# A change to a kernel

A Trainium2 kernel in Tile for eight cores. Each change is traced through the code before it is run; then its result is given, and at the end why.

## The inputs

From the reference program:

~~~python
kernel_name = 'mk_adaln_d1_jaxref_r2_8aa7f7'
_drawn_inputs = setup_float32
def setup_float32(seed: int=0):
    np.random.seed(seed)
    _w = jnp.asarray
    def _L0_attn_setup():
        import jax, jax.numpy as jnp
        import numpy as np
        B, S, E, H = (2, 1024, 1024, 16)
        D = E // H
        key = jax.random.key(0)
        ks = jax.random.split(key, 5)
        scale = 0.02
        return {'x': jax.random.normal(ks[0], (B, S, E), dtype=jnp.float32), 'Wq': jax.random.normal(ks[1], (E, E), dtype=jnp.float32) * scale, 'Wk': jax.random.normal(ks[2], (E, E), dtype=jnp.float32) * scale, 'Wv': jax.random.normal(ks[3], (E, E), dtype=jnp.float32) * scale, 'Wo': jax.random.normal(ks[4], (E, E), dtype=jnp.float32) * scale, 'bo': jnp.zeros((E,), dtype=jnp.float32)}
    _L0_attn_in = _L0_attn_setup()
    def _L0_ffn_setup():
        import jax, jax.numpy as jnp
        import numpy as np
        K = 2
        SCALING = 16.0 / 16.0
        key = jax.random.key(0)
        ks = jax.random.split(key, 7)
        B, T, D, O, E, R = (2, 2048, 1024, 1024, 8, 16)
        return {'x': jax.random.normal(ks[0], (B, T, D), dtype=jnp.float32), 'W': jax.random.normal(ks[1], (O, D), dtype=jnp.float32) * (1.0 / np.sqrt(D)), 'b': jax.random.normal(ks[2], (O,), dtype=jnp.float32) * 0.02, 'lora_A': jax.random.normal(ks[3], (E, R, D), dtype=jnp.float32) * (1.0 / np.sqrt(D)), 'lora_B': jax.random.normal(ks[4], (E, O, R), dtype=jnp.float32) * 0.02, 'gate_w': jax.random.normal(ks[5], (E, D), dtype=jnp.float32) * 0.02, 'gate_b': jax.random.normal(ks[6], (E,), dtype=jnp.float32) * 0.02}
    _L0_ffn_in = _L0_ffn_setup()
    _L0_c = _w((lambda *s: np.random.randn(*s).astype(np.float32) * 0.05)(4, 1024))
    _L0_wmod = _w((lambda *s: np.random.randn(*s).astype(np.float32) * 0.05)(1024, 6 * 1024) * 1024 ** (-0.5))
    _d = {'L0_attn_x': _L0_attn_in['x'], 'L0_attn_Wq': _L0_attn_in['Wq'], 'L0_attn_Wk': _L0_attn_in['Wk'], 'L0_attn_Wv': _L0_attn_in['Wv'], 'L0_attn_Wo': _L0_attn_in['Wo'], 'L0_attn_bo': _L0_attn_in['bo'], 'L0_ffn_W': _L0_ffn_in['W'], 'L0_ffn_b': _L0_ffn_in['b'], 'L0_ffn_lora_A': _L0_ffn_in['lora_A'], 'L0_ffn_lora_B': _L0_ffn_in['lora_B'], 'L0_ffn_gate_w': _L0_ffn_in['gate_w'], 'L0_ffn_gate_b': _L0_ffn_in['gate_b'], 'L0_c': _L0_c, 'L0_wmod': _L0_wmod}
    _x0 = _d['L0_attn_x']
    _d['L0_attn_x'] = jax.random.normal(jax.random.fold_in(jax.random.key(0), 1), (4, 1024, 1024), dtype=_x0.dtype)
    del _x0
    return _d
def setup_float32(seed=0):
    import zlib
    import numpy as np
    out = dict(_drawn_inputs(seed))
    spreads = {'L0_attn_bo': (0.0, 1.046)}
    factors = {'L0_attn_Wq': 8.0,
     'L0_attn_Wk': 8.0,
     'L0_attn_Wv': 5.798,
     'L0_attn_Wo': 5.807,
     'L0_ffn_b': 37.982,
     'L0_ffn_lora_A': 4.06,
     'L0_ffn_lora_B': 4.047,
     'L0_ffn_gate_w': 4.643,
     'L0_ffn_gate_b': 43.445}
    for name, (base, spread) in spreads.items():
        noise = np.random.default_rng([zlib.crc32(name.encode()), seed]).standard_normal(out[name].shape)
        drawn = base * np.exp(spread * noise) if base else spread * noise
        out[name] = jnp.asarray(drawn.astype(out[name].dtype))
    for name, factor in factors.items():
        out[name] = (out[name] * factor).astype(out[name].dtype)
    return out
def setup_inputs():
    return {k: jnp.asarray(v).astype(jnp.bfloat16) for k, v in setup_float32(0).items()}
~~~

## The kernel

This version passes the check below. Parts that the changes do not touch are left out, as marked.

~~~python
import concourse.bass as bass
import concourse.tile as tile
from concourse import mybir
from concourse.libnrt import (
    PhysicalAddress,
    TRN2_NUM_CORES_PER_NODE,
    get_dma_mask_from_physical,
    logical_to_physical_core_id,
)
from concourse.kernels.custom_comms.operand import DstId, remote_transfer
BF = mybir.dt.bfloat16
HF = mybir.dt.float16
F32 = mybir.dt.float32
ALU = mybir.AluOpType
ACTF = mybir.ActivationFunctionType
AX = mybir.AxisListType
ENG = mybir.EngineType
GROUPS = [list(range(8))]
BATCH = ("core_a", "core_b")
def input_shard_spec():
    return {
        "L0_attn_x": (BATCH, None, None),
        "L0_attn_Wq": ("hbm", None),
        "L0_attn_Wk": ("hbm", None),
        "L0_attn_Wv": ("hbm", None),
    }
def _arm_addr(arm, rank):
    lg = arm.logical % TRN2_NUM_CORES_PER_NODE
    return logical_to_physical_core_id(
        lg - lg % 8 + rank, arm.node_id_4 & 1, trn_type="TRN2"
    )
def p2p(tc, tcc, plan, idle=None):
    for arm in tc.SwitchCoreId([ENG.Pool], n=2 * TRN2_NUM_CORES_PER_NODE):
        lg = arm.logical % TRN2_NUM_CORES_PER_NODE
        rank = lg % 8
        me = logical_to_physical_core_id(lg, arm.node_id_4 & 1, trn_type="TRN2")
        taken, transfers = 0, []
        for dst, src_ap, dst_ap, sem, n in plan(rank):
            pd = _arm_addr(arm, dst)
            free = get_dma_mask_from_physical(me, pd) & ~taken
            eng = [e for e in range(16) if free >> e & 1][:n]
            assert len(eng) == n
            mask = sum(1 << e for e in eng)
            taken |= mask
            pa = PhysicalAddress.from_phys(pd)
            transfers.append(
                remote_transfer(
                    dst_ids=[DstId(rid=pa.rid, pnc=pa.pnc)],
                    dma_engine_mask=mask,
                    remote_sem=sem.sem,
                    src=src_ap,
                    dst=dst_ap,
                )
            )
        if transfers:
            tcc.remote_dma_fused(transfers)
        else:
            tcc.wait_entry_barrier(synchronizes=[idle])
def kernel(tc, ins, outs):
    nc = tc.nc
    x = ins["L0_attn_x"]
    Wq, Wk, Wv, Wo = (ins["L0_attn_" + n] for n in ("Wq", "Wk", "Wv", "Wo"))
    bo, W, bf = ins["L0_attn_bo"], ins["L0_ffn_W"], ins["L0_ffn_b"]
# ... lines 64 to 67 left out
    V, S, G, T = nc.vector, nc.scalar, nc.gpsimd, nc.tensor
# ... lines 69 to 71 left out
    def open_pool(p):
        o = p.__enter__()
        stack.append(p)
        return o
    def close_pool(n=1):
        for _ in range(n):
            stack.pop().__exit__(None, None, None)
    P = open_pool(tc.sbuf_pool(name="P", bufs=1))
    S.preload_act_table_set("natural_log_exp_and_others")
    eps_t = P.tile([128, 1], F32, name="eps_t")
    V.memset(eps_t[:], 1e-5)
    one_t = P.tile([128, 1], F32, name="one_t")
    V.memset(one_t[:], 1.0)
    Q = open_pool(tc.sbuf_pool(name="Q", bufs=1))
    H = open_pool(tc.sbuf_pool(name="H", bufs=1))
    A = open_pool(tc.sbuf_pool(name="A", bufs=1))
    psM = open_pool(tc.psum_pool(name="psM", bufs=4))
    psX = open_pool(tc.psum_pool(name="psX", bufs=4))
    def ps_m(shape, dt, name):
        return psM.tile(shape, dt, name=name, tag="mm")
    xall = Q.tile([128, 8, 1024], BF, name="xall", offset=0)
    xh = Q.tile([128, 8, 1024], HF, name="xh", offset=16384)
    c_sb = P.tile([32, 128], BF, name="c_sb")
# ... lines 95 to 97 left out
    for j in range(2):
        wm1.append(P.tile([128, 4, 256], BF, name="wm1", tag="nat", bufs=8))
# ... lines 100 to 103 left out
    def nat(src, name, shape=(128, 1024), pool=None):
        t = (pool or P).tile(list(shape), BF, name=name, tag="nat", bufs=8)
        dmas.append(nc.sync.dma_start(out=t[:], in_=src))
        return t
    for i in range(8):
        nc.sync.dma_start(out=xall[:, i, :], in_=x[0, i * 128 : (i + 1) * 128, :])
    wqk, wm2 = {}, []
    def load_weights():
        first = len(dmas)
# ... lines 113 to 119 left out
        for d in dmas[first:]:
            tc.add_manual_dep(
# ... lines 122 to 125 left out
    ident = P.tile([128, 128], BF, name="ident")
    identf = P.tile([128, 128], F32, name="identf")
# ... lines 128 to 133 left out
    identh = P.tile([128, 128], HF, name="identh")
    G.tensor_copy(out=identh[:], in_=identf[:])
    cmask = P.tile([128, 128], F32, name="cmask")
# ... lines 137 to 141 left out
    cmaskT = P.tile([128, 128], F32, name="cmaskT")
# ... lines 143 to 147 left out
    iota8 = P.tile([128, 8], F32, name="iota8")
    for i in range(8):
        G.memset(iota8[:, i : i + 1], float(i))
    sc_e = P.tile([32, 128], F32, name="sc_e")
    sc_b = P.tile([32, 3, 128], BF, name="sc_b")
    scT = P.tile([128, 8, 3, 4], BF, name="scT")
    def silu():
        S.activation(sc_e[:], c_sb[:], ACTF.Exp, scale=-1.0)
        V.tensor_scalar_add(sc_e[:], sc_e[:], 1.0)
        V.reciprocal(sc_e[:], sc_e[:])
        G.tensor_tensor(out=sc_e[:], in0=sc_e[:], in1=c_sb[:], op=ALU.mult)
        for w in range(3):
            G.tensor_copy(out=sc_b[:, w, :], in_=sc_e[:])
            if w < 2:
                G.tensor_tensor(out=sc_e[:], in0=sc_e[:], in1=sc_b[:, w, :], op=ALU.subtract)
        scT_ps = ps_m([128, 3, 32], BF, "scT_ps")
        for w in range(3):
            T.transpose(scT_ps[:, w, :], sc_b[:, w, :], ident[0:32, 0:32])
        S.copy(out=scT[:], in_=scT_ps[:].rearrange("p w (b k) -> p k w b", b=4))
    modR1 = P.tile([128, 8, 2], F32, name="modR1")
    modR2 = P.tile([128, 8, 4], F32, name="modR2")
    def modulation(wm, nt, modR, name, psum):
# ... lines 170 to 178 left out
        ms = P.tile([128, nt, 4], F32, name=name + "_s")
        V.tensor_copy(out=ms[:], in_=pm[:, :, 2, :])
        V.tensor_tensor(out=ms[:], in0=pm[:, :, 1, :], in1=ms[:], op=ALU.add)
        mo = P.tile([128, 8, nt], F32, name=name + "_o")
# ... lines 183 to 193 left out
    WqT = H.tile([128, 8, 512], BF, name="WqT")
    WkT = H.tile([128, 8, 512], BF, name="WkT")
    WvT = H.tile([128, 8, 512], BF, name="WvT")
    hT = H.tile([128, 8, 1024], HF, name="hT")
    def transpose_rows(src, dst, o, psum, eng):
        pt = psum([128, 8, 128], BF, "pt")
        for kt in range(8):
            T.transpose(pt[:, kt, :], src[:, kt * 128 : (kt + 1) * 128], ident[:])
        if eng is S:
            S.copy(out=dst[:, :, o * 128 : (o + 1) * 128], in_=pt[:])
        else:
            eng.tensor_copy(out=dst[:, :, o * 128 : (o + 1) * 128], in_=pt[:])
    def rsqrt(o, var):
        S.activation(o, var, ACTF.Ln, bias=eps_t[:, 0:1])
        S.activation(o, o, ACTF.Exp, scale=-0.5)
    def ln_stats(xt, pool):
        st = pool.tile([128, 2, 6], F32, name="st", tag="st", bufs=3)
        for u in range(2):
            V.bn_stats(out=st[:, u, :], in_=xt[:, u * 512 : (u + 1) * 512])
        mv = pool.tile([128, 2], F32, name="mv", tag="mv", bufs=3)
        V.bn_aggr(out=mv[:], in_=st[:])
        rs = pool.tile([128, 1], F32, name="rs", tag="rs", bufs=3)
        rsqrt(rs[:], mv[:, 1:2])
        return mv, rs
    def ln_apply(xt, xn, mv, rs, pool, eng):
        if eng is S:
            nb = pool.tile([128, 1], F32, name="nb", tag="nb", bufs=3)
# ... lines 221 to 230 left out
    sc_a = P.tile([128, 8], F32, name="sc_a")
    def transpose_x(hf, who):
        for e2 in range(4):
            pt = psX.tile([128, 2, 4, 128], HF, name="ptx", tag="x")
            for u in range(2):
                et = e2 * 2 + u
                for i in range(4):
                    T.transpose(
                        pt[:, u, i, :], xh[:, hf * 4 + i, et * 128 : (et + 1) * 128], identh[:]
                    )
            for u in range(2):
                et = e2 * 2 + u
                o_ap = hT[:, et, hf * 512 : (hf + 1) * 512]
                i_ap = pt[:, u, :, :].rearrange("p i t -> p (i t)")
                if who[e2] == "V":
                    V.tensor_scalar(
                        out=o_ap, in0=i_ap, scalar1=sc_a[:, et : et + 1],
                        scalar2=mod1[:, et : et + 1], op0=ALU.mult, op1=ALU.add,
                    )
                else:
                    S.activation(
                        o_ap, i_ap, ACTF.Identity, bias=mod1[:, et : et + 1],
                        scale=sc_a[:, et : et + 1],
                    )
    rs8 = P.tile([128, 8], F32, name="rs8")
    mv8 = P.tile([128, 8, 2], F32, name="mv8")
    def stats_v(i):
        st = P.tile([128, 2, 6], F32, name="st", tag="st", bufs=8)
        for u in range(2):
            V.bn_stats(out=st[:, u, :], in_=xall[:, i, u * 512 : (u + 1) * 512])
        V.bn_aggr(out=mv8[:, i, :], in_=st[:])
    def stats_s(i):
        sm = P.tile([128, 2], F32, name="sm", tag="sm", bufs=4)
        S.activation(xh[:, i, :], xall[:, i, :], ACTF.Identity, scale=1.0 / 1024, accum_out=mv8[:, i, 0:1])
        S.mul(out=sm[:, 0:1], in_=mv8[:, i, 0:1], mul=-1.0)
        S.activation(xh[:, i, :], xall[:, i, :], ACTF.Square, bias=sm[:, 0:1], accum_out=sm[:, 1:2])
        S.mul(out=mv8[:, i, 1:2], in_=sm[:, 1:2], mul=1.0 / 1024)
    def rstd(hf):
        sl = slice(hf * 4, hf * 4 + 4)
        rsqrt(rs8[:, sl], mv8[:, sl, 1])
    nb8 = P.tile([128, 8], F32, name="nb8")
    def apply_g(i):
        G.tensor_scalar(
            out=nb8[:, i : i + 1], in0=mv8[:, i, 0:1], scalar1=rs8[:, i : i + 1], scalar2=-1.0,
            op0=ALU.mult, op1=ALU.mult,
        )
        G.tensor_scalar(
            out=xh[:, i, :], in0=xall[:, i, :], scalar1=rs8[:, i : i + 1], scalar2=nb8[:, i : i + 1],
            op0=ALU.mult, op1=ALU.add,
        )
    def apply_v(i):
        V.tensor_scalar(
            out=xh[:, i, :], in0=xall[:, i, :], scalar1=mv8[:, i, 0:1], scalar2=rs8[:, i : i + 1],
            op0=ALU.subtract, op1=ALU.mult,
        )
    sc_f = P.tile([128, 8], F32, name="sc_f")
    gates = {}
    def mod_late():
        mod2 = modulation(lambda kt: wm2[kt // 2][:, kt % 2, :], 4, modR2, "mod2", ps_m)
        gates["m"] = mod2
    def mod_late_vecs():
        mod2 = gates["m"]
        G.tensor_scalar_add(sc_f[:], mod2[:, 16:24], 1.0)
        for c, name in ((0, "g_a"), (3, "g_f")):
            m = mod2[:, c * 8 : (c + 1) * 8]
            g = P.tile([128, 8], F32, name=name)
            s = P.tile([128, 8], F32, name=name + "s")
            G.tensor_scalar(out=s[:], in0=m, scalar1=0.0, scalar2=2.0, op0=ALU.is_ge, op1=ALU.mult)
            G.tensor_scalar_add(s[:], s[:], -1.0)
            G.tensor_tensor(out=g[:], in0=s[:], in1=m, op=ALU.mult)
            G.tensor_scalar_max(g[:], g[:], 0.25)
            G.tensor_tensor(out=g[:], in0=g[:], in1=s[:], op=ALU.mult)
            gates[name] = g
    Vt = A.tile([128, 8, 8, 65], HF, name="Vt")
    mx = A.tile([128, 4, 2, 8], F32, name="mx")
    ctxT = P.tile([128, 4, 1024], HF, name="ctxT")
    ctxall = P.tile([128, 8, 512], HF, name="ctxall")
    qk2 = {}
    ka_t = [A.tile([65, 2, 1024], HF, name=f"ka{i}") for i in range(3)]
    qa_t = [A.tile([65, 2, 1024], HF, name=f"qa{i}") for i in range(3)]
    units = []
    def place(lst, a, b):
        tot = float(sum(c for c, _ in lst))
        acc = 0.0
        for c, f in lst:
            units.append((a + (b - a) * acc / tot, len(units), f))
            acc += c
    def proj_qk(hp):
        res = []
        for n in range(2):
            for nm, WT_, aug in (("q", WqT, qa_t), ("k", WkT, ka_t)):
                st = {}
                def first(nm=nm, WT_=WT_, n=n, st=st):
                    if n == 0:
                        qk2[nm, hp] = A.tile([128, 1024], HF, name=nm + "p", tag=nm + "p", bufs=2)
                    st["ps"] = ps_m([128, 512], F32, "mm")
                    mms(nm, WT_, n, st, 0)
                def mms(nm, WT_, n, st, k0):
                    for kt in range(k0, k0 + 4):
                        T.matmul(
                            st["ps"][:], lhsT=WT_[:, kt, hp * 128 : (hp + 1) * 128],
                            rhs=hT[:, kt, n * 512 : (n + 1) * 512],
                            start=(kt == 0), stop=(kt == 7),
                        )
                def second(nm=nm, WT_=WT_, n=n, st=st, aug=aug):
                    mms(nm, WT_, n, st, 4)
                    t = qk2[nm, hp]
                    sl = t[:, n * 512 : (n + 1) * 512]
                    if nm == "q":
                        S.mul(out=sl, in_=st["ps"][:], mul=0.125)
                    else:
                        S.copy(out=sl, in_=st["ps"][:])
                    if n == 1:
                        for u in range(2):
                            nc.sync.dma_start(
                                out=aug[hp % 3][0:64, u, :], in_=t[u * 64 : (u + 1) * 64, :]
                            )
                res += [(2048, first), (2048, second)]
        return res
    def proj_v():
        res = []
        for i in range(8):
            st = {}
            def mms(k0, i, st):
                for kt in range(k0, k0 + 4):
                    T.matmul(
                        st["ps"][:], lhsT=hT[:, kt, i * 128 : (i + 1) * 128],
                        rhs=WvT[:, kt, :], start=(kt == 0), stop=(kt == 7),
                    )
            def first(i=i, st=st):
                st["ps"] = ps_m([128, 512], F32, "mm")
                mms(0, i, st)
            def second(i=i, st=st):
                mms(4, i, st)
                S.copy(out=Vt[:, i, :, 0:64], in_=st["ps"][:].rearrange("p (h d) -> p h d", h=8))
            res += [(2048, first), (2048, second)]
        return res
    def pass1(hp):
        def unit(rows):
            q, k = qk2["q", hp], qk2["k", hp]
            ps = psA.tile([128, 2, 1024], F32, name="p1", tag="p1")
            c0, spans = 0, []
            for i in rows:
                n = 128 * (i + 1)
                d = 0
                while d < n:
                    w = min(n - d, 512 - (c0 + d) % 512)
                    for u in range(2):
                        T.matmul(
                            ps[:, u, c0 + d : c0 + d + w],
                            lhsT=q[u * 64 : (u + 1) * 64, i * 128 : (i + 1) * 128],
                            rhs=k[u * 64 : (u + 1) * 64, d : d + w], start=True, stop=True,
                        )
                    d += w
                spans.append((i, c0, c0 + n))
                c0 += n
            for i, a, b in spans:
                dg = ps[:, :, b - 128 : b]
                V.tensor_tensor(
                    out=dg, in0=dg, in1=cmask[:].unsqueeze(1).broadcast_to([128, 2, 128]), op=ALU.add
                )
            for i, a, b in spans:
                V.tensor_reduce(out=mx[:, hp, :, i], in_=ps[:, :, a:b], axis=AX.X, op=ALU.max)
        return [
            (128 * sum(i + 1 for i in rows), lambda rows=rows: unit(rows))
            for rows in ((7,), (6, 0), (5, 1), (4, 2), (3,))
        ] + [(1, lambda: neg_max(hp))]
    nmbs = {}
    def neg_max(hp):
        nmbs[hp] = A.tile([128, 16], HF, name="nmb", tag="nmb", bufs=2)
        V.tensor_scalar_mul(nmbs[hp][:], mx[:, hp].rearrange("p u i -> p (u i)"), -1.0 / 64)
    def max_rows(hp):
        nmb = nmbs[hp]
        pm = ps_m([16, 128], HF, "pm")
        T.transpose(pm[:], nmb[:], identh[:])
        mr = A.tile([16, 128], HF, name="mr", tag="mr", bufs=2)
        V.tensor_copy(out=mr[:], in_=pm[:])
        for u in range(2):
            nc.sync.dma_start(
                out=qa_t[hp % 3][64:65, u, :].rearrange("o (i t) -> o i t", i=8),
                in_=mr[u * 8 : (u + 1) * 8, :],
            )
    OFF = [1024]
    for j in range(8):
        OFF.append(OFF[-1] + 1024 - 128 * (j + 1))
    PTs, ctxs = {}, {}
    def scores(h):
        hp, u = h // 2, h % 2
        qa, ka = qa_t[hp % 3], ka_t[hp % 3]
        dms = {}
        def diag(j4):
            if j4 == 0:
                PTs[h] = A.tile([128, OFF[8]], BF, name="PT", tag="PT", bufs=2)
            ps = ps_m([128, 512], F32, "p2")
            for jj in range(4):
                sl = slice((j4 * 4 + jj) * 128, (j4 * 4 + jj + 1) * 128)
                T.matmul(
                    ps[:, jj * 128 : (jj + 1) * 128], lhsT=ka[:, u, sl], rhs=qa[:, u, sl],
                    start=True, stop=True,
                )
            dm = dms[j4] = A.tile([128, 4, 128], F32, name="dm", tag="dm", bufs=2)
            dv = dm[:].rearrange("p j t -> p (j t)")
            S.copy(out=dv, in_=ps[:])
            G.tensor_tensor(
                out=dm[:], in0=dm[:], in1=cmaskT[:].unsqueeze(1).broadcast_to([128, 4, 128]), op=ALU.add,
            )
        def diag_exp(j4):
            S.activation(
                PTs[h][:, j4 * 512 : (j4 + 1) * 512], dms[j4][:].rearrange("p j t -> p (j t)"), ACTF.Exp
            )
        def off(b):
            ps = ps_m([128, 512], F32, "p2")
            lo = 1024 + b * 512
            for j in range(8):
                s, e = max(lo, OFF[j]), min(lo + 512, OFF[j + 1])
                if s < e:
                    q0 = 128 * (j + 1) + s - OFF[j]
                    T.matmul(
                        ps[:, s - lo : e - lo], lhsT=ka[:, u, j * 128 : (j + 1) * 128],
                        rhs=qa[:, u, q0 : q0 + e - s], start=True, stop=True,
                    )
            S.activation(PTs[h][:, lo : lo + 512], ps[:], ACTF.Exp)
        offs = [(512, lambda b=b: off(b)) for b in range(7)]
        dg = [(512, lambda: diag(0)), (512, lambda: diag(1))]
        ex = [(1, lambda: diag_exp(0)), (1, lambda: diag_exp(1))]
        return dg[:1] + offs[:2] + dg[1:] + offs[2:4] + ex[:1] + offs[4:] + ex[1:]
    def values(h):
        hp, u = h // 2, h % 2
        def half_(hf):
            if u == 0 and hf == 0:
                ctxs[hp] = A.tile([128, 8, 128], HF, name="ctx", tag="ctx", bufs=2)
            PT, ctx = PTs[h], ctxs[hp]
            av = ps_m([128, 4, 65], F32, "av")
            for ii in range(4):
                i = hf * 4 + ii
                for j in range(i + 1):
                    o0 = OFF[j] + (i - j - 1) * 128 if j < i else j * 128
                    T.matmul(
                        av[:, ii, :], lhsT=PT[:, o0 : o0 + 128], rhs=Vt[:, j, h, :],
                        start=(j == 0), stop=(j == i),
                    )
            rc = A.tile([128, 4], F32, name="rc", tag="rc", bufs=3)
            V.reciprocal(rc[:], av[:, :, 64])
            V.tensor_tensor(
                out=ctx[:, hf * 4 : hf * 4 + 4, u * 64 : (u + 1) * 64],
                in0=av[:, :, 0:64], in1=rc[:].unsqueeze(2).broadcast_to([128, 4, 64]),
                op=ALU.mult,
            )
        return [(650, lambda: half_(0)), (1690, lambda: half_(1))]
    cx = {}
    def open_ctx():
        cx["cm"] = tc.collective(replica_groups=GROUPS, shared_outs=[ctxall[:]], sems=4, stream="ctx")
        cx["cc"] = cx["cm"].__enter__()
    def send_ctx(hp):
        pt = ps_m([128, 8, 128], HF, "ptc")
        for i in range(8):
            T.transpose(pt[:, i, :], ctxs[hp][:, i, :], identh[:])
        V.tensor_copy(out=ctxT[:, hp, :], in_=pt[:].rearrange("p i t -> p (i t)"))
        def plan(rank):
            g = rank % 2
            return [
                (rank - g + d, ctxT[:, hp, d * 512 : (d + 1) * 512], ctxall[:, 4 * g + hp, :], cx["cc"].sems[hp], 8)
                for d in range(2)
            ]
        p2p(tc, cx["cc"], plan)
        cx["cc"].wait_inc(cx["cc"].sems[hp], 16, acquire=[ctxall[:, hp, :], ctxall[:, 4 + hp, :]])
    def big_weight(src, dst, g):
        def one(o):
            t = nat(src[o * 128 : (o + 1) * 128, :], "wb")
            G.tensor_scalar(
                out=t[:], in0=t[:], scalar1=gates[g][:, o : o + 1], scalar2=1.0, op0=ALU.mult, op1=ALU.mult
            )
            transpose_rows(t, late[dst], o, ps_m, S if src is Wo else V)
        return [(1024, lambda o=o: one(o)) for o in range(8)]
    late = {}
    def ones():
        G.memset(Vt[:, :, :, 64:65], 1.0)
        for t in ka_t:
            G.memset(t[64:65, :, :], 64.0)
    def open_late():
        late["WoT"] = Q.tile([128, 8, 1024], BF, name="WoT", offset=0)
        late["WT"] = Q.tile([128, 8, 1024], BF, name="WT", offset=16384)
    AT = P.tile([128, 8, 136], BF, name="AT")
    lBT = P.tile([128, 1024], BF, name="lBT")
    gbb = P.tile([128, 2, 1024], F32, name="gbb")
    bcf = P.tile([128, 2, 8], F32, name="bcf")
    bch = P.tile([128, 2, 2, 8], BF, name="bch")
    gbc = P.tile([128, 8], F32, name="gbc")
    x1 = P.tile([128, 4, 1024], F32, name="x1")
    def bias_rows(u):
        brow = P.tile([8, 128], BF, name="brow", tag="brow", bufs=2)
        nc.sync.dma_start(out=brow[:], in_=(bo, bf)[u][:].rearrange("(k p) -> k p", p=128))
        pb = ps_m([128, 8], BF, "pb")
        T.transpose(pb[:], brow[:], ident[0:8, 0:8])
        V.tensor_tensor(out=bcf[:, u, :], in0=pb[:], in1=(gates["g_a"], gates["g_f"])[u][:], op=ALU.mult)
        V.tensor_copy(out=bch[:, u, 0, :], in_=bcf[:, u, :])
        V.tensor_tensor(out=bch[:, u, 1, :], in0=bcf[:, u, :], in1=bch[:, u, 0, :], op=ALU.subtract)
        for hf in range(2):
            pr = ps_m([128, 512], F32, "pr")
            for k4 in range(4):
                kt = hf * 4 + k4
                for w in range(2):
                    T.matmul(
                        pr[:, k4 * 128 : (k4 + 1) * 128],
                        lhsT=bch[:, u, w, kt : kt + 1].broadcast_to([128, 128]),
                        rhs=ident[:], start=(w == 0), stop=(w == 1),
                    )
            S.copy(out=gbb[:, u, hf * 512 : (hf + 1) * 512], in_=pr[:])
    def x1_prep(t):
        xr = nat(x[0, bass.ds(half * 512 + t * 128, 128), :], "xr")
        G.tensor_tensor(out=x1[:, t, :], in0=xr[:], in1=gbb[:, 0, :], op=ALU.add)
    def lora_prep():
        la = nat(lA[:, :, :].rearrange("e r d -> (e r) d"), "la")
        gwt = P.tile([8, 1024], BF, name="gwt", tag="nat", bufs=8)
        nc.sync.dma_start(out=gwt[:], in_=gw[:, :])
        transpose_rows(la, AT, 0, ps_m, V)
        pg = ps_m([128, 8, 8], BF, "pg")
        for kt in range(8):
            T.transpose(pg[:, kt, :], gwt[:, kt * 128 : (kt + 1) * 128], ident[0:8, 0:8])
        V.tensor_copy(out=AT[:, :, 128:136], in_=pg[:])
    def lora_prep_b():
        lbn = P.tile([128, 8, 8, 16], BF, name="lbn", tag="nat", bufs=8)
# ... lines 553 to 556 left out
        for ot in range(8):
            G.tensor_scalar(
                out=lbn[:, ot, :, :], in0=lbn[:, ot, :, :], scalar1=gates["g_f"][:, ot : ot + 1], scalar2=1.0,
                op0=ALU.mult, op1=ALU.mult,
            )
        pl = ps_m([128, 8, 128], BF, "pl")
        for ot in range(8):
            T.transpose(pl[:, ot, :], lbn[:, ot, :, :].rearrange("p e r -> p (e r)"), ident[:])
        V.tensor_copy(out=lBT[:], in_=pl[:].rearrange("p o t -> p (o t)"))
        gbr = P.tile([128, 8], BF, name="gbr")
        nc.sync.dma_start(out=gbr[:], in_=gb_[:].unsqueeze(0).broadcast_to([128, 8]))
        V.tensor_copy(out=gbc[:], in_=gbr[:])
    def w_late(kind, o):
        if kind == "v":
            t = nat(Wv[o * 128 : (o + 1) * 128, :], "wv")
            transpose_rows(t, WvT, o, ps_m, V)
        else:
            if (kind, o) in wqk:
                t = wqk[kind, o]
            else:
                t = nat((Wq if kind == "q" else Wk)[o * 128 : (o + 1) * 128, :], "wqk")
            transpose_rows(t, WqT if kind == "q" else WkT, o, ps_m, V)
    def one(f, at, *a):
        place([(1, lambda: f(*a))], at, at)
    one(w_late, 3, "q", 1)
    one(w_late, 5, "k", 1)
    one(mod_late, 7)
    place(proj_qk(1), 9.5, 19)
    place(pass1(0), 10, 28)
    one(max_rows, 33.5, 0)
    for o in range(4):
        one(w_late, 11 + 2 * o, "v", o)
    one(mod_late_vecs, 17)
    one(ones, 17.5)
    one(open_ctx, 18)
    one(open_late, 18)
    place(proj_v(), 19.5, 41)
    place(big_weight(Wo, "WoT", "g_a"), 21, 39)
    one(w_late, 37, "q", 2)
    one(w_late, 38.5, "k", 2)
    place(pass1(1), 30, 46)
    one(max_rows, 51.5, 1)
    place(proj_qk(2), 41, 50)
    one(w_late, 44, "q", 3)
    one(w_late, 47, "k", 3)
    place(pass1(2), 50, 65)
    one(max_rows, 70, 2)
    place(proj_qk(3), 52, 66)
    place(pass1(3), 67, 82)
    one(max_rows, 87, 3)
    one(bias_rows, 26, 0)
    one(bias_rows, 28, 1)
    for t in range(4):
        one(x1_prep, 30 + 2 * t, t)
    place(big_weight(W, "WT", "g_f"), 86, 113)
    one(lora_prep, 76)
    one(lora_prep_b, 86)
    for h in range(8):
        a = 40 + 8.6 * h
        place(scores(h), a, a + 8.3)
        place(values(h), a + 10.5, a + 13)
        if h % 2:
            one(send_ctx, a + 15, h // 2)
    head = proj_qk(0)
    with tc.manual_schedule(engines={ENG.PE, ENG.DVE, ENG.Activation, ENG.Pool}):
        silu()
        for i in range(4):
            stats_v(i)
        mod1 = modulation(lambda kt: wm1[kt // 4][:, kt % 4, :], 2, modR1, "mod1", ps_m)
        load_weights()
        rstd(0)
# ... lines 628 to 637 left out
        transpose_x(0, "SVSS")
        transpose_rows(wqk["q", 0], WqT, 0, ps_m, V)
        transpose_rows(wqk["k", 0], WkT, 0, ps_m, V)
        apply_v(4)
        apply_v(5)
        apply_g(6)
        apply_v(7)
        for _, f in head[:4]:
            f()
        transpose_x(1, "SVSV")
    close_pool()
    psA = open_pool(tc.psum_pool(name="psA", bufs=1, reuse_waits="tile"))
    units.sort(key=lambda z: (z[0], z[1]))
    with tc.manual_schedule(engines={ENG.PE, ENG.DVE, ENG.Activation, ENG.Pool}):
        for _, f in head[4:]:
            f()
        for _, _, f in units:
            f()
    cx["cm"].__exit__(None, None, None)
    close_pool(3)
    close_pool()
    F = open_pool(tc.sbuf_pool(name="F", bufs=1, reuse_waits="tile"))
    psZ = open_pool(tc.psum_pool(name="psZ", bufs=8, reuse_waits="tile"))
    def ps_z(shape, dt, name):
        return psZ.tile(shape, dt, name=name, tag="z")
    recvb = F.tile([128, 4, 8, 1024], BF, name="recvb")
    PIECES = [(0, 0, 1024), (1, 0, 1024), (2, 0, 1024), (3, 0, 512), (3, 512, 768), (3, 768, 1024)]
    ccx = tc.collective(replica_groups=GROUPS, shared_outs=[recvb[:]], sems=len(PIECES), stream="out")
    cc = ccx.__enter__()
    NINC = 3 * 16 + 4 * 8
    ybs = {}
    def send_y(p, yb):
        t, lo, hi = PIECES[p]
        def plan(rank):
            if rank == 0:
                return []
            return [(0, yb[:, lo:hi], recvb[:, t, rank, lo:hi], cc.sems[p], 16 if rank < 4 else 8)]
        p2p(tc, cc, plan, recvb[:, t, 0, lo:hi])
    def arrivals(p):
        t, lo, hi = PIECES[p]
        for arm in tc.SwitchCoreId([ENG.Pool, ENG.SP], n=2 * TRN2_NUM_CORES_PER_NODE):
            if arm.logical % 8 == 0:
                o = out[:, :, lo:hi].rearrange("b (g t p) e -> t p (b g) e", g=2, t=4)[t]
                nc.sync.dma_start(out=o[:, 0, :], in_=ybs[t][:, lo:hi])
                cc.wait_inc(cc.sems[p], NINC, acquire=[recvb[:, t, 1:8, lo:hi]])
                nc.sync.dma_start(out=o[:, 1:8, :], in_=recvb[:, t, 1:8, lo:hi])
    po = {}
    def out_a(t, kts, first, last):
        for hf in range(2):
            if first:
                po[t, hf] = ps_z([128, 512], F32, "po")
            ps = po[t, hf]
            ks = [g * 4 + hp for hp in kts for g in range(2)]
            for n, kt in enumerate(ks):
                T.matmul(
                    ps[:], lhsT=ctxall[:, kt, t * 128 : (t + 1) * 128],
                    rhs=late["WoT"][:, kt, hf * 512 : (hf + 1) * 512],
                    start=(first and n == 0), stop=(last and n == len(ks) - 1),
                )
            if last:
                sl = x1[:, t, hf * 512 : (hf + 1) * 512]
                V.tensor_tensor(out=sl, in0=ps[:], in1=sl, op=ALU.add)
    def ffn_ln(t):
        xn = F.tile([128, 1024], HF, name="xn", tag="xn", bufs=3)
        mv, rs = ln_stats(x1[:, t, :], F)
        ln_apply(x1[:, t, :], xn[:], mv, rs, F, V)
        G.tensor_tensor(out=x1[:, t, :], in0=x1[:, t, :], in1=gbb[:, 1, :], op=ALU.add)
        return xn
    def ffn_t(xn):
        h2 = F.tile([128, 8, 128], HF, name="h2", tag="h2", bufs=3)
        for u in range(2):
            pt = ps_z([128, 4, 128], HF, "pth")
            for k4 in range(4):
                kt = u * 4 + k4
                T.transpose(pt[:, k4, :], xn[:, kt * 128 : (kt + 1) * 128], identh[:])
            for k4 in range(4):
                kt = u * 4 + k4
                if u:
                    V.tensor_scalar(
                        out=h2[:, kt, :], in0=pt[:, k4, :], scalar1=sc_f[:, kt : kt + 1],
                        scalar2=gates["m"][:, 8 + kt : 9 + kt], op0=ALU.mult, op1=ALU.add,
                    )
                else:
                    S.activation(
                        h2[:, kt, :], pt[:, k4, :], ACTF.Identity, bias=gates["m"][:, 8 + kt : 9 + kt],
                        scale=sc_f[:, kt : kt + 1],
                    )
        return h2
    def ffn_pa(t, h2):
        pa = ps_z([128, 136], F32, "pa")
        for kt in range(8):
            T.matmul(pa[:], lhsT=h2[:, kt, :], rhs=AT[:, kt, :], start=(kt == 0), stop=(kt == 7))
        return pa
    def ffn_g(pa):
        lg = F.tile([128, 8], F32, name="lg", tag="lg", bufs=2)
        V.tensor_tensor(out=lg[:], in0=pa[:, 128:136], in1=gbc[:], op=ALU.add)
        m8 = F.tile([128, 8], F32, name="m8", tag="m8", bufs=2)
        V.max(out=m8[:], in_=lg[:])
        ix = F.tile([128, 8], mybir.dt.uint32, name="ix", tag="ix", bufs=2)
        V.max_index(out=ix[:], in_max=m8[:], in_values=lg[:])
        ixf = F.tile([128, 2], F32, name="ixf", tag="ixf", bufs=2)
        V.tensor_copy(out=ixf[:], in_=ix[:, 0:2])
        ge = F.tile([128, 4], F32, name="ge", tag="ge", bufs=2)
        S.activation(ge[:, 2:3], m8[:, 0:1], ACTF.Exp, scale=-1.0, bias=m8[:, 1:2])
        S.activation(ge[:, 3:4], ge[:, 2:3], ACTF.Ln, bias=one_t[:, 0:1])
        S.activation(ge[:, 0:1], ge[:, 3:4], ACTF.Exp, scale=-1.0)
        S.activation(ge[:, 1:2], ge[:, 0:1], ACTF.Identity, scale=-1.0, bias=one_t[:, 0:1])
        gt = F.tile([128, 2, 8], F32, name="gt", tag="gt", bufs=2)
        for u in range(2):
            V.tensor_scalar(
                out=gt[:, u, :], in0=iota8[:], scalar1=ixf[:, u : u + 1], scalar2=ge[:, u : u + 1],
                op0=ALU.is_equal, op1=ALU.mult,
            )
        V.tensor_tensor(out=gt[:, 0, :], in0=gt[:, 0, :], in1=gt[:, 1, :], op=ALU.add)
        xa = F.tile([128, 8, 16], HF, name="xa", tag="xa", bufs=2)
        V.tensor_tensor(
            out=xa[:], in0=pa[:, 0:128].rearrange("p (e r) -> p e r", e=8),
            in1=gt[:, 0, :].unsqueeze(2).broadcast_to([128, 8, 16]), op=ALU.mult,
        )
        return xa
    def ffn_x(xa):
        pxa = ps_z([128, 128], HF, "pxa")
        T.transpose(pxa[:], xa[:].rearrange("p e r -> p (e r)"), identh[:])
        xaT = F.tile([128, 128], HF, name="xaT", tag="xaT", bufs=2)
        V.tensor_copy(out=xaT[:], in_=pxa[:])
        return xaT
    def ffn_b(t, h2, hf):
        ps = ps_z([128, 512], F32, "py")
        for kt in range(8):
            T.matmul(
                ps[:], lhsT=h2[:, kt, :], rhs=late["WT"][:, kt, hf * 512 : (hf + 1) * 512],
                start=(kt == 0), stop=False,
            )
        return ps
    def ffn_c(t, pss, xaT, hfs):
        if hfs[0] == 0:
            ybs[t] = F.tile([128, 1024], BF, name="yb", tag="yb", bufs=4)
        yb = ybs[t]
        for hf in hfs:
            T.matmul(
                pss[hf][:], lhsT=xaT[:], rhs=lBT[:, hf * 512 : (hf + 1) * 512], start=False, stop=True
            )
        for p, (tt, lo, hi) in enumerate(PIECES):
            if tt != t or not hfs[0] * 512 <= lo < hfs[-1] * 512 + 512:
                continue
            c = lo
            while c < hi:
                e = min(hi, (c // 512 + 1) * 512)
                V.tensor_tensor(
                    out=yb[:, c:e], in0=pss[c // 512][:, c % 512 : (e - 1) % 512 + 1],
                    in1=x1[:, t, c:e], op=ALU.add,
                )
                c = e
            send_y(p, yb)
    def run(l):
        for _, f in l:
            f()
    with tc.manual_schedule(engines={ENG.PE, ENG.DVE, ENG.Activation, ENG.Pool}):
        xn, h2, xa = {}, {}, {}
        out_a(0, (0, 1, 2), True, False)
        out_a(1, (0, 1, 2), True, False)
        out_a(0, (3,), False, True)
        xn[0] = ffn_ln(0)
        out_a(1, (3,), False, True)
        xn[1] = ffn_ln(1)
        out_a(2, (0, 1, 2, 3), True, True)
        h2[0] = ffn_t(xn[0])
        xn[2] = ffn_ln(2)
        out_a(3, (0, 1, 2, 3), True, True)
        xa[0] = ffn_g(ffn_pa(0, h2[0]))
        for t in range(4):
            pss = {0: ffn_b(t, h2[t], 0)}
            if t < 3:
                h2[t + 1] = ffn_t(xn[t + 1])
            xaT = ffn_x(xa[t])
            if t == 3:
                ffn_c(t, pss, xaT, (0,))
            pss[1] = ffn_b(t, h2[t], 1)
            if t < 3:
                pa = ffn_pa(t + 1, h2[t + 1])
            ffn_c(t, pss, xaT, (0, 1) if t < 3 else (1,))
            if t < 3:
                xa[t + 1] = ffn_g(pa)
            if t < 1:
                xn[t + 3] = ffn_ln(t + 3)
    for p in range(len(PIECES)):
        arrivals(p)
    ccx.__exit__(None, None, None)
    while stack:
        close_pool()
~~~

## The check

Each version is built for the chip and then run in the instruction-level simulator with its race detector on. The run must end, and the outputs must be finite and agree with the reference within bounds. A version can fail by a data race, a semaphore race, a deadlock, NaN or inf, wrong values, a read of memory that it has not written, or a refusal by the build. The simulator fills memory that was never written with NaN and refuses most reads of bytes that still belong to an earlier tile. Tile gives a tile its slot at its first write; tiles of one tag take their slots in the order in which the code first writes them, while other ready work may be reordered; a deadlock over slots is found when the kernel is built.

## Change 1, to the kernel above

~~~diff
--- before.py
+++ after.py
@@ -308,13 +308,50 @@
     qk2 = {}
     ka_t = [A.tile([65, 2, 1024], HF, name=f"ka{i}") for i in range(3)]
     qa_t = [A.tile([65, 2, 1024], HF, name=f"qa{i}") for i in range(3)]
-    units = []
-    def place(lst, a, b):
-        tot = float(sum(c for c, _ in lst))
-        acc = 0.0
-        for c, f in lst:
-            units.append((a + (b - a) * acc / tot, len(units), f))
-            acc += c
+    clk = {"PE": 0.0, "V": 0.0, "S": 0.0, "G": 0.0}
+    ready = {}
+    ring, ring_n = [0.0] * 4, [0]
+    p1_free = [0.0]
+    class Unit:
+        def __init__(self, f, pe, post=(), bank=None, need=(), give=None, lat=0.0):
+            self.f, self.pe, self.post, self.bank = f, pe, post, bank
+            self.need, self.give, self.lat = need, give, lat
+        def start(self):
+            t = clk["PE"]
+            for n in self.need:
+                t = max(t, ready.get(n, 1e9))
+            if self.bank in ("g", "open"):
+                t = max(t, ring[ring_n[0] % 4])
+            if self.bank == "p1":
+                t = max(t, p1_free[0])
+            return t
+        def issue(self):
+            t = self.start()
+            if self.pe:
+                clk["PE"] = t + self.pe
+            e = t + self.pe
+            for eng, d in self.post:
+                if eng == "*":
+                    eng = pick()
+                    d = d if eng == "V" else 1.5 * d
+                    self.eng = {"V": V, "S": S}[eng]
+                e = clk[eng] = max(clk[eng], e + 0.2) + d
+            if self.bank in ("g", "open"):
+                slot = ring_n[0] % 4
+                ring_n[0] += 1
+                ring[slot] = 1e9 if self.bank == "open" else e + 0.1
+                if self.bank == "open":
+                    open_slot.append(slot)
+            elif self.bank == "close":
+                ring[open_slot.pop(0)] = e + 0.1
+            elif self.bank == "p1":
+                p1_free[0] = e + 0.1
+            if self.give:
+                ready[self.give] = e + self.lat
+            self.f(self) if self.post and self.post[0][0] == "*" else self.f()
+    open_slot = []
+    def pick():
+        return "V" if max(clk["V"], clk["PE"]) <= max(clk["S"], clk["PE"]) + 0.3 else "S"
     def proj_qk(hp):
         res = []
         for n in range(2):
@@ -345,7 +382,11 @@
                             nc.sync.dma_start(
                                 out=aug[hp % 3][0:64, u, :], in_=t[u * 64 : (u + 1) * 64, :]
                             )
-                res += [(2048, first), (2048, second)]
+                g = f"qk{hp}" if n == 1 and nm == "k" else None
+                res += [
+                    Unit(first, 1.05, bank="open", need=[f"w{hp}"] if hp else []),
+                    Unit(second, 1.05, [("S", 0.5)], bank="close", give=g, lat=0.2),
+                ]
         return res
     def proj_v():
         res = []
@@ -363,7 +404,10 @@
             def second(i=i, st=st):
                 mms(4, i, st)
                 S.copy(out=Vt[:, i, :, 0:64], in_=st["ps"][:].rearrange("p (h d) -> p h d", h=8))
-            res += [(2048, first), (2048, second)]
+            res += [
+                Unit(first, 1.05, bank="open", need=["wv"]),
+                Unit(second, 1.05, [("S", 0.5)], bank="close", give="V" if i == 7 else None),
+            ]
         return res
     def pass1(hp):
         def unit(rows):
@@ -391,10 +435,17 @@
                 )
             for i, a, b in spans:
                 V.tensor_reduce(out=mx[:, hp, :, i], in_=ps[:, :, a:b], axis=AX.X, op=ALU.max)
+            if rows == (3,):
+                neg_max(hp)
         return [
-            (128 * sum(i + 1 for i in rows), lambda rows=rows: unit(rows))
-            for rows in ((7,), (6, 0), (5, 1), (4, 2), (3,))
-        ] + [(1, lambda: neg_max(hp))]
+            Unit(
+                lambda rows=rows: unit(rows), pe, [("V", dve)], "p1", [f"qk{hp}"],
+                f"nm{hp}" if rows == (3,) else None, 0.3,
+            )
+            for rows, pe, dve in (
+                ((7,), 0.8, 2.7), ((6, 0), 0.75, 3.2), ((5, 1), 0.75, 3.2), ((4, 2), 0.75, 3.2), ((3,), 0.5, 1.9)
+            )
+        ]
     nmbs = {}
     def neg_max(hp):
         nmbs[hp] = A.tile([128, 16], HF, name="nmb", tag="nmb", bufs=2)
@@ -450,9 +501,15 @@
                         rhs=qa[:, u, q0 : q0 + e - s], start=True, stop=True,
                     )
             S.activation(PTs[h][:, lo : lo + 512], ps[:], ACTF.Exp)
-        offs = [(512, lambda b=b: off(b)) for b in range(7)]
-        dg = [(512, lambda: diag(0)), (512, lambda: diag(1))]
-        ex = [(1, lambda: diag_exp(0)), (1, lambda: diag_exp(1))]
+        need = [f"m{hp}"] + ([f"av{h - 2}"] if h > 1 else [])
+        offs = [Unit(lambda b=b: off(b), 0.33, [("S", 0.48)], "g", need, f"pt{h}") for b in range(7)]
+        dg = [
+            Unit(lambda j=j: diag(j), 0.27, [("S", 0.48), ("G", 1.3)], "g", need, f"dm{h}{j}", 0.2)
+            for j in range(2)
+        ]
+        ex = [
+            Unit(lambda j=j: diag_exp(j), 0, [("S", 0.52)], None, [f"dm{h}{j}"], f"pt{h}") for j in range(2)
+        ]
         return dg[:1] + offs[:2] + dg[1:] + offs[2:4] + ex[:1] + offs[4:] + ex[1:]
     def values(h):
         hp, u = h // 2, h % 2
@@ -476,7 +533,10 @@
                 in0=av[:, :, 0:64], in1=rc[:].unsqueeze(2).broadcast_to([128, 4, 64]),
                 op=ALU.mult,
             )
-        return [(650, lambda: half_(0)), (1690, lambda: half_(1))]
+        return [
+            Unit(lambda: half_(0), 0.35, [("V", 0.6)], "g", [f"pt{h}", "V"]),
+            Unit(lambda: half_(1), 0.9, [("V", 0.6)], "g", [f"pt{h}", "V"], f"av{h}"),
+        ]
     cx = {}
     def open_ctx():
         cx["cm"] = tc.collective(replica_groups=GROUPS, shared_outs=[ctxall[:]], sems=4, stream="ctx")
@@ -494,14 +554,6 @@
             ]
         p2p(tc, cx["cc"], plan)
         cx["cc"].wait_inc(cx["cc"].sems[hp], 16, acquire=[ctxall[:, hp, :], ctxall[:, 4 + hp, :]])
-    def big_weight(src, dst, g):
-        def one(o):
-            t = nat(src[o * 128 : (o + 1) * 128, :], "wb")
-            G.tensor_scalar(
-                out=t[:], in0=t[:], scalar1=gates[g][:, o : o + 1], scalar2=1.0, op0=ALU.mult, op1=ALU.mult
-            )
-            transpose_rows(t, late[dst], o, ps_m, S if src is Wo else V)
-        return [(1024, lambda o=o: one(o)) for o in range(8)]
     late = {}
     def ones():
         G.memset(Vt[:, :, :, 64:65], 1.0)
@@ -566,57 +618,108 @@
         gbr = P.tile([128, 8], BF, name="gbr")
         nc.sync.dma_start(out=gbr[:], in_=gb_[:].unsqueeze(0).broadcast_to([128, 8]))
         V.tensor_copy(out=gbc[:], in_=gbr[:])
-    def w_late(kind, o):
-        if kind == "v":
-            t = nat(Wv[o * 128 : (o + 1) * 128, :], "wv")
-            transpose_rows(t, WvT, o, ps_m, V)
+    rows, queue, taken = {}, [], [0]
+    def stage(key, src, gate=None):
+        queue.append((key, src, gate))
+    def prefetch(upto):
+        while taken[0] < min(upto, len(queue)):
+            key, src, _ = queue[taken[0]]
+            rows[key] = nat(src, key[0])
+            taken[0] += 1
+    def used():
+        rows["n"] = rows.get("n", 0) + 1
+        prefetch(rows["n"] + 7)
+    def rowT(key, dst, o):
+        def f(u):
+            d = dst if not isinstance(dst, str) else late[dst]
+            transpose_rows(rows[key], d, o, ps_m, u.eng)
+            used()
+        return f
+    def scale(key, g, o):
+        def f():
+            t = rows[key]
+            G.tensor_scalar(
+                out=t[:], in0=t[:], scalar1=gates[g][:, o : o + 1], scalar2=1.0, op0=ALU.mult, op1=ALU.mult
+            )
+        return f
+    fill, pool_q = [], []
+    def simple_w(kind, o, give):
+        if o != 1 or kind == "v":
+            src = {"q": Wq, "k": Wk, "v": Wv}[kind]
+            stage((kind, o), src[o * 128 : (o + 1) * 128, :])
+            f = rowT((kind, o), {"q": WqT, "k": WkT, "v": WvT}[kind], o)
         else:
-            if (kind, o) in wqk:
-                t = wqk[kind, o]
-            else:
-                t = nat((Wq if kind == "q" else Wk)[o * 128 : (o + 1) * 128, :], "wqk")
-            transpose_rows(t, WqT if kind == "q" else WkT, o, ps_m, V)
-    def one(f, at, *a):
-        place([(1, lambda: f(*a))], at, at)
-    one(w_late, 3, "q", 1)
-    one(w_late, 5, "k", 1)
-    one(mod_late, 7)
-    place(proj_qk(1), 9.5, 19)
-    place(pass1(0), 10, 28)
-    one(max_rows, 33.5, 0)
+            def f(u):
+                transpose_rows(wqk[kind, o], {"q": WqT, "k": WkT}[kind], o, ps_m, u.eng)
+        fill.append(Unit(f, 0.53, [("*", 0.6)], "g", give=give, lat=0.2))
+    def gated_w(src, name, g):
+        res = []
+        for o in range(8):
+            key = (name, o)
+            stage(key, src[o * 128 : (o + 1) * 128, :], g)
+            pool_q.append(Unit(scale(key, g, o), 0, [("G", 1.1)], None, ["gates"], f"sc{name}{o}", 0.2))
+            pool_q[-1].key = key
+            res.append(Unit(rowT(key, name, o), 0.53, [("*", 0.6)], "g", [f"sc{name}{o}"]))
+        return res
+    simple_w("q", 1, None)
+    simple_w("k", 1, "w1")
+    fill.append(Unit(mod_late, 0.9, [("V", 0.4)], "g", give="mod2", lat=5.0))
+    fill.extend(proj_qk(1))
     for o in range(4):
-        one(w_late, 11 + 2 * o, "v", o)
-    one(mod_late_vecs, 17)
-    one(ones, 17.5)
-    one(open_ctx, 18)
-    one(open_late, 18)
-    place(proj_v(), 19.5, 41)
-    place(big_weight(Wo, "WoT", "g_a"), 21, 39)
-    one(w_late, 37, "q", 2)
-    one(w_late, 38.5, "k", 2)
-    place(pass1(1), 30, 46)
-    one(max_rows, 51.5, 1)
-    place(proj_qk(2), 41, 50)
-    one(w_late, 44, "q", 3)
-    one(w_late, 47, "k", 3)
-    place(pass1(2), 50, 65)
-    one(max_rows, 70, 2)
-    place(proj_qk(3), 52, 66)
-    place(pass1(3), 67, 82)
-    one(max_rows, 87, 3)
-    one(bias_rows, 26, 0)
-    one(bias_rows, 28, 1)
-    for t in range(4):
-        one(x1_prep, 30 + 2 * t, t)
-    place(big_weight(W, "WT", "g_f"), 86, 113)
-    one(lora_prep, 76)
-    one(lora_prep_b, 86)
+        simple_w("v", o, "wv" if o == 3 else None)
+    fv = proj_v()
+    fill.extend(fv[:8])
+    fill.append(Unit(lambda: (mod_late_vecs(), open_ctx(), open_late()), 0, [("G", 3.0)], None, ["mod2"], "gates"))
+    fill.extend(fv[8:])
+    simple_w("q", 2, None)
+    simple_w("k", 2, "w2")
+    fill.extend(proj_qk(2))
+    fill.append(Unit(lambda: bias_rows(0), 1.3, [("S", 1.0)], "g", ["gates"]))
+    fill.append(Unit(lambda: bias_rows(1), 1.3, [("S", 1.0)], "g", ["gates"], "bias"))
+    fill.extend(gated_w(Wo, "WoT", "g_a"))
+    simple_w("q", 3, None)
+    simple_w("k", 3, "w3")
+    fill.extend(proj_qk(3))
+    fill.extend(gated_w(W, "WT", "g_f"))
+    fill.append(Unit(lora_prep, 0.9, [("V", 0.8)], "g"))
+    fill.append(Unit(lora_prep_b, 0.6, [("V", 0.7)], "g", ["gates"]))
+    p1s = [u for hp in range(4) for u in pass1(hp)]
+    pms = [
+        Unit(lambda hp=hp: max_rows(hp), 0.1, [("V", 0.2)], "g", [f"nm{hp}"], f"m{hp}", 2.6) for hp in range(4)
+    ]
+    heads = []
     for h in range(8):
-        a = 40 + 8.6 * h
-        place(scores(h), a, a + 8.3)
-        place(values(h), a + 10.5, a + 13)
-        if h % 2:
-            one(send_ctx, a + 15, h // 2)
+        sc, vl = scores(h), (values(h - 1) if h else [])
+        heads += sc[:6] + vl + sc[6:]
+        if h % 2 == 0 and h:
+            heads.append(
+                Unit(lambda hp=h // 2 - 1: send_ctx(hp), 0.6, [("V", 0.7)], "g", [f"av{h - 1}"])
+            )
+    heads += values(7) + [Unit(lambda: send_ctx(3), 0.6, [("V", 0.7)], "g", ["av7"])]
+    xq = [Unit(lambda t=t: x1_prep(t), 0, [("G", 2.4)], None, ["bias"]) for t in range(4)]
+    def merge():
+        streams = [pms, p1s, heads, fill]
+        while any(streams):
+            best = None
+            for pr, st in enumerate(streams):
+                if not st:
+                    continue
+                t = st[0].start()
+                late_ = max(0.0, t - clk["PE"] - 0.05)
+                if pr == 2 and late_ == 0 and clk["S"] > clk["PE"] + 1.5:
+                    late_ = clk["S"] - clk["PE"] - 1.5
+                if best is None or late_ < best[0]:
+                    best = (late_, st)
+            assert best[0] < 1e8
+            best[1].pop(0).issue()
+            if clk["G"] <= clk["PE"]:
+                for st in (xq, pool_q):
+                    if st and st[0].start() <= clk["PE"] and (st is xq or st[0].key in rows):
+                        st.pop(0).issue()
+                        break
+        for st in (xq, pool_q):
+            while st:
+                st.pop(0).issue()
     head = proj_qk(0)
     with tc.manual_schedule(engines={ENG.PE, ENG.DVE, ENG.Activation, ENG.Pool}):
         silu()
@@ -642,17 +745,17 @@
         apply_v(5)
         apply_g(6)
         apply_v(7)
-        for _, f in head[:4]:
-            f()
+        ones()
+        for u in head[:4]:
+            u.issue()
         transpose_x(1, "SVSV")
     close_pool()
     psA = open_pool(tc.psum_pool(name="psA", bufs=1, reuse_waits="tile"))
-    units.sort(key=lambda z: (z[0], z[1]))
     with tc.manual_schedule(engines={ENG.PE, ENG.DVE, ENG.Activation, ENG.Pool}):
-        for _, f in head[4:]:
-            f()
-        for _, _, f in units:
-            f()
+        for u in head[4:]:
+            u.issue()
+        prefetch(4)
+        merge()
     cx["cm"].__exit__(None, None, None)
     close_pool(3)
     close_pool()
@@ -794,17 +897,14 @@
             f()
     with tc.manual_schedule(engines={ENG.PE, ENG.DVE, ENG.Activation, ENG.Pool}):
         xn, h2, xa = {}, {}, {}
-        out_a(0, (0, 1, 2), True, False)
-        out_a(1, (0, 1, 2), True, False)
-        out_a(0, (3,), False, True)
+        every = (0, 1, 2, 3)
+        out_a(0, every, True, True)
         xn[0] = ffn_ln(0)
-        out_a(1, (3,), False, True)
+        out_a(1, every, True, True)
+        h2[0] = ffn_t(xn[0])
         xn[1] = ffn_ln(1)
-        out_a(2, (0, 1, 2, 3), True, True)
-        h2[0] = ffn_t(xn[0])
-        xn[2] = ffn_ln(2)
-        out_a(3, (0, 1, 2, 3), True, True)
         xa[0] = ffn_g(ffn_pa(0, h2[0]))
+        out_a(2, every, True, True)
         for t in range(4):
             pss = {0: ffn_b(t, h2[t], 0)}
             if t < 3:
@@ -818,8 +918,10 @@
             ffn_c(t, pss, xaT, (0, 1) if t < 3 else (1,))
             if t < 3:
                 xa[t + 1] = ffn_g(pa)
-            if t < 1:
-                xn[t + 3] = ffn_ln(t + 3)
+            if t < 2:
+                xn[t + 2] = ffn_ln(t + 2)
+            if t == 0:
+                out_a(3, every, True, True)
     for p in range(len(PIECES)):
         arrivals(p)
     ccx.__exit__(None, None, None)
~~~

### Trace

1. The diff in order.
   - `place`/`units` give way to `Unit`, `clk`, `ready`, `ring`: a build-time cost model that only decides emission order.
   - `proj_qk`, `proj_v`, `pass1`, `scores`, `values` return `Unit`s; `neg_max` moves into the `(3,)` unit.
   - `big_weight` and `w_late` become `stage`, `prefetch`, `scale`, `rowT` (tag "nat", 8 slots).
   - `fill`, `heads`, `p1s`, `pms`, `xq`, `pool_q` are merged greedily.
   - `ones()` moves to the first phase.
   - The tail reorders `out_a` and `ffn_ln` (tags "z", "xn", "h2").

2. Build-time order. `assert best[0] < 1e8` fires if every stream head is infinite. `heads` waits on `m{hp}`, that on `nm{hp}`, that on `qk{hp}`, which `fill` gives for hp 1 to 3 and `head`, before `merge()`, for hp 0. `fill` is infinite only at a gated `rowT` whose `scale` is not issued. The gates unit sits inside `fv`, and Wo rows 0 to 4 are in `rows` after v3 (`prefetch(4 + 7)` takes 11: v 4, q2, k2, Wo 5). Roughly 20 µs of modelled PE work (half of `fv`, `proj_qk(2)`, both `bias_rows`) lie between the gates and the first Wo `rowT`, and each scale costs G 1.1, so scales run ahead. With the other streams empty, a scale sets G to PE+1.3 and its `rowT` moves PE past G+0.2+0.53, so the next scale is admitted. The assert holds by this arithmetic.

3. "mm" banks, four slots. Can an open projection bank be starved? `first` marks its slot 1e9; the next three "g" units take other slots, the fourth starts at 1e9, and `second` in `fill` has start `clk["PE"]`, so it is picked. `bias_rows` allocates three tiles (`pb` and two `pr`) and `lora_prep` two, while the ring counts one each. Both live in `fill`, so neither falls between a `first` and its `second`. Units that can fall there (`off`, `diag`, `half_`, `max_rows`, `send_ctx`) allocate one each and emit their reader at once. At most three tiles stand beside the open one, so the undercount does no harm.

4. "nat" slots at the start. Earlier tiles: two `wm1` (read by `mod1`), and `load_weights` (partly left out) supplies `wm2`, four tiles by `wm2[kt // 2]`, plus `wqk`. If `wqk` holds q0, k0, q1, k1, six tiles are live when `prefetch(4)` asks for four, so two must wait for a later reader. The q1/k1 `rowT`s and `mod_late` head `fill`, need only loaded rows and banks, and nothing from those prefetch DMAs. No cycle forms. SP is not in the manual engine list either.

5. "nat" in the middle. After use n, `prefetch(n + 7)` leaves at most seven unread rows. After k2, n=6 and taken=13: Wo0..Wo6 live. `x1_prep` then takes the eighth slot: `xr` is read by the G add emitted directly after it. Does the second `xr` need a row's slot? By allocation from free slots it can take the first `xr`'s, released by an earlier G instruction, or that of a row already read. The scales of Wo0..Wo6 have by then been emitted, as `pool_q` was eligible since the gates, so G does not stand in front of a scale that a row needs. At the end, n=17 gives taken=24, all rows; `lora_prep` and `lora_prep_b` follow the last W `rowT` in `fill`, with no row outstanding.

6. Who writes the rows before `rowT` reads them? `rows[key]` is set by `nat` with its DMA; the pool loop tests `st[0].key in rows` before a scale. Ungated v and q/k keys: v0..v3 come from `prefetch(4)`, and each use keeps seven ahead. `wqk[kind, 1]` rests on left-out lines, where the old code had a fallback; it cannot be judged further here.

7. `qa_t[hp % 3]`, `ka_t[hp % 3]`: hp=3 overwrites hp=0. `proj_qk(3)` needs only "w3", no head. Can it be emitted before `scores(1)` and so change the values read? `fill` before qk3 costs PE about 1.06+0.9+8.4+2.1+16.8+1.06+8.4+2.6+4.2+1.06 = 46.6 µs. `m0` comes after five `p1` units of about 14 µs DVE plus 2.6. `heads` outranks `fill` on ties; `values(0)` waits for "V", given near 29 µs. After that only five score units of h=1 remain, against some 17 µs of `fill`. `scores(1)` is emitted first. `max_rows(3)` comes later still.

8. "qp"/"kp" bufs=2: `proj_qk(2)` needs `pass1(0)` emitted, about 15 µs against 30; `proj_qk(3)` needs `pass1(1)`, about 30 against 46 plus head work. These hold, with `p1s` ranked above `fill`.

9. Head order: for each h, `sc[:6]`, `values(h-1)`, `sc[6:]`. PT has two slots; PT of h is first written in `diag(0)`, after `values(h-2)` was emitted during h-1. `values(h-1)` follows all scores of h-1, both `diag_exp` included: 1024 + 7·512 = 4608 = `OFF[8]`, fully written. `send_ctx(0)` stands after h=2's block, so ctx tile 2 finds a free slot. `dm` needs two slots, and both exps precede the next head.

10. `ones()` writes `Vt[..., 64:65]` and `ka_t` row 64 earlier; projections write columns 0:64 and rows 0:64 only, so no byte is overwritten. `open_late` still runs before any `rowT` into `late`, and `xall`/`xh` are last read in phase one.

11. `neg_max` in the `(3,)` unit follows all eight `mx` columns: rows 7, 6, 0, 5, 1, 4, 2, 3. `mod_late_vecs` and `open_ctx` precede every use of `gates` and of `cx["cc"]`. `send_ctx` sends before it waits, on every core alike.

12. Tail. `ffn_ln(2)` at t=0 follows `out_a(2)`; `out_a(3)` follows at t=0, `ffn_ln(3)` at t=1, `ffn_t(xn[3])` at t=2. `h2[1]` uses `xn[1]`, made before the loop. "z" tiles: `po` is drained by the V add at once, and `py`, `pth`, `pxa`, `pa` stay under eight with readers emitted soon after. `ffn_c(t)` reads x1 after the G add in `ffn_ln(t)`.

13. Weighing: no certain fault appears. The riskiest new access is the write of `qa_t[0]`/`ka_t[0]` by hp=3 with no declared need; it closes on the 46 µs of `fill` and the priority of `heads`. Second is "nat" look-ahead, closed by `prefetch(rows["n"] + 7)` against eight slots. The expected result is a pass, with a slot deadlock as the residual risk.

Verdict before the run: it passes the check (chance of passing: 74 in 100).

### Result

The version passed the check.

## Why change 1 passed

A near version read memory that it had not written, or went out of bounds:

~~~text
concourse.bass_interp.WorkerFailure: Worker process crashed during simulation: 1 (exit code 1), 2 (exit code 1), 3 (exit code 1), 4 (exit code 1), 5 (exit code 1), 6 (exit code 1), 7 (exit code 1), 8 (exit code 1)
Worker 1 raised RuntimeError: Attempt to read data for sbuf tensor ka0_189 (id: 37) accessed memory that's partially uninitialized
(The other workers' errors are in this exception's `raised`, and on stderr.)
~~~

From that version to this one:

~~~diff
--- before.py
+++ after.py
@@ -670,5 +670,5 @@
     fv = proj_v()
     fill.extend(fv[:8])
-    fill.append(Unit(lambda: (mod_late_vecs(), open_ctx(), ones(), open_late()), 0, [("G", 9.0)], None, ["mod2"], "gates"))
+    fill.append(Unit(lambda: (mod_late_vecs(), open_ctx(), open_late()), 0, [("G", 3.0)], None, ["mod2"], "gates"))
     fill.extend(fv[8:])
     simple_w("q", 2, None)
@@ -746,4 +746,5 @@
         apply_g(6)
         apply_v(7)
+        ones()
         for u in head[:4]:
             u.issue()
~~~

The easiest place to break was row 64 of the `ka` tiles. The projections fill only `aug[hp % 3][0:64, u, :]`; row 64 comes solely from `G.memset(t[64:65, :, :], 64.0)` in `ones()`, and `diag` and `off` read all 65 rows through `lhsT=ka[:, u, sl]` and `lhsT=ka[:, u, j * 128 : (j + 1) * 128]`. In the near version `ones()` sat in the unit that gives "gates", inside `fill`. `scores` needs `m{hp}` and, from h=2, `av{h - 2}`; nothing there names "gates". So `scores(0)` could be emitted once `m0` was given, before the memset in program order. Tile orders a read after writes already traced, so such a read has no writer to wait for. The message agrees: a read of `ka0_189` found it "partially uninitialized": `ka0` serves hp 0 first, and the DMAs of `head`, all emitted before `merge()`, write its rows 0:64, which leaves row 64; the message itself names neither instruction nor row.

Here `ones()` is called after `apply_v(7)` in the first manual block, before `merge()` emits anything, so the memset precedes every reader whatever the model's clocks say. The same call fills `Vt[:, :, :, 64:65]`. Rule, from the code and the message: the writer must be emitted before the first reader. The original kernel had `one(ones, 17.5)` against first scores at 40.

On a chip. No chip run of this version is shown, and a pass in the simulator leaves that open.

The trace in hindsight. The forecast was right, but the decisive place is closed only in passing. Step 10 says `ones()` runs earlier and checks overwriting; it never asks who writes `ka` row 64 before `scores` reads it. Step 13 names hp=3's overwrite of `qa_t[0]` as riskiest; the near version's failure was the unwritten part of `ka0`. The counts of step 5 stand: `queue` holds 4 v, 2 q/k, 8 Wo, 2 q/k and 8 W keys, 24, so taken=24 at n=17 is all rows, and "n=6 and taken=13" holds too. Step 1 is wrong that the cost model "only decides emission order": `pick()` also chooses, through `u.eng`, whether V or S copies each transposed row block. Step 9 is wrong that PT is first written in `diag(0)`: that unit only calls `A.tile`, and the first write is the `S.activation` in `off(0)`, which still comes after `values(h-2)`. Step 4 rests on left-out `load_weights`, step 6 on `wqk`. The pass settles the slot-deadlock doubts of steps 3 to 5 for this build.

To carry over. When fixed emission times become a greedy merge, check that each one-off initialiser, such as a constant row beside DMA-filled rows, is emitted before every reader or is named in that reader's `need`.
